# Full-partition Pool set-up and a reordered wait in the row-gather loop of a windowed GNN kernel

A Trainium2 kernel in raw Bass, reviewed for correctness before it was run.

## The reference

~~~python
import numpy as np
import jax
import jax.numpy as jnp
def _softmax(x, axis=-1):
    return jax.nn.softmax(x, axis=axis)
def _gelu(x):
    return jax.nn.gelu(x, approximate=True)
def _silu(x):
    return jax.nn.silu(x)
def _sigmoid(x):
    return jax.nn.sigmoid(x)
def _layernorm(x, axis=-1, eps=1e-05):
    m = jnp.mean(x, axis=axis, keepdims=True)
    v = jnp.var(x, axis=axis, keepdims=True)
    return (x - m) / jnp.sqrt(v + eps)
def _scatter_add(tgt, idx, src, axis=0):
    return tgt.at[idx].add(src)
def _segment_sum(src, seg, n):
    return jax.ops.segment_sum(src, seg, n)
kernel_name = 'mk_gnn_preln_d1_gnn_r32_a0715b'
def setup_inputs(seed: int=0):
    np.random.seed(seed)
    _w = jnp.asarray
    def _rec_inputs():
        import jax
        import jax.numpy as jnp
        _gk = jax.random.key(seed)
        x = -0.0009044 + 1 * jax.random.normal(jax.random.fold_in(_gk, 1), (3125, 16), jnp.float32)
        _s = jax.random.randint(jax.random.fold_in(_gk, 2), (50000,), 0, 3125, jnp.int32)
        _d = jax.random.randint(jax.random.fold_in(_gk, 3), (50000,), 0, 3125, jnp.int32)
        _loop = jnp.arange(3125, dtype=jnp.int32)
        src = jnp.concatenate([_s, _d, _loop])
        dst = jnp.concatenate([_d, _s, _loop])
        _o = jnp.argsort(dst, stable=True)
        src = src[_o]
        dst = dst[_o]
        edge_attr_64 = -2.32664e-05 + 0.999985 * jax.random.normal(jax.random.fold_in(_gk, 12), (103125, 64), jnp.float32)
        edge_weight1 = jax.random.uniform(jax.random.fold_in(_gk, 13), (103125, 1), jnp.float32, 0.0, 1)
        return (x, src, dst, edge_attr_64, edge_weight1)
    x, src, dst, edge_attr_64, edge_weight1 = _rec_inputs()
    def _L0_gnn_setup():
        import jax, jax.numpy as jnp
        import numpy as np
        N_NODES = 3125
        N_EDGES = 200000
        H = 16
        RF_DIM = 64
        key = jax.random.key(seed)
        ks = jax.random.split(key, 7)
        feat = jax.random.normal(ks[0], (N_NODES, H), dtype=jnp.float32)
        review_feat = jax.random.normal(ks[1], (N_EDGES, RF_DIM), dtype=jnp.float32)
        edge_w = jax.random.uniform(ks[2], (N_EDGES, 1), dtype=jnp.float32)
        src_idx = jax.random.randint(ks[3], (N_EDGES,), 0, N_NODES, dtype=jnp.int32)
        dst_idx = jax.random.randint(ks[4], (N_EDGES,), 0, N_NODES, dtype=jnp.int32)
        b1 = float(np.sqrt(6.0 / (H + H)))
        W_node = jax.random.uniform(ks[5], (H, H), minval=-b1, maxval=b1, dtype=jnp.float32)
        b2 = float(np.sqrt(6.0 / (H + RF_DIM)))
        W_review = jax.random.uniform(ks[6], (H, RF_DIM), minval=-b2, maxval=b2, dtype=jnp.float32)
        return {'feat': feat, 'review_feat': review_feat, 'edge_w': edge_w, 'src_idx': src_idx, 'dst_idx': dst_idx, 'W_node': W_node, 'W_review': W_review}
    _L0_gnn_all = _L0_gnn_setup()
    _L0_gnn_in = {k: v for k, v in _L0_gnn_all.items() if k in ('W_node', 'W_review')}
    del _L0_gnn_all
    return {'x': x, 'src': src, 'dst': dst, 'edge_attr_64': edge_attr_64, 'edge_weight1': edge_weight1, 'L0_gnn_W_node': _L0_gnn_in['W_node'], 'L0_gnn_W_review': _L0_gnn_in['W_review']}
def reference(x, src, dst, edge_attr_64, edge_weight1, L0_gnn_W_node, L0_gnn_W_review):
    import jax
    import jax.numpy as jnp
    def _L0_gnn_ref(feat, review_feat, edge_w, src_idx, dst_idx, W_node, W_review):
        import jax, jax.numpy as jnp
        import numpy as np
        N_NODES = 3125
        N_EDGES = 200000
        H = 16
        RF_DIM = 64
        h = feat @ W_node.T
        rf = review_feat @ W_review.T
        m = (h[src_idx] + rf) * edge_w
        rst = jax.ops.segment_sum(m, dst_idx, num_segments=N_NODES)
        return rst
    h = jnp.maximum(_layernorm(x, axis=-1), 0.0)
    x = x + _L0_gnn_ref(h, edge_attr_64, edge_weight1, src, dst, L0_gnn_W_node, L0_gnn_W_review)
    return x
_drawn_inputs = setup_inputs
def setup_inputs(seed=0):
    import zlib
    import numpy as np
    out = dict(_drawn_inputs(seed))
    spreads = {}
    factors = {}
    for name, (base, spread) in spreads.items():
        noise = np.random.default_rng([zlib.crc32(name.encode()), seed]).standard_normal(out[name].shape)
        drawn = base * np.exp(spread * noise) if base else spread * noise
        out[name] = jnp.asarray(drawn.astype(out[name].dtype))
    for name, factor in factors.items():
        out[name] = (out[name] * factor).astype(out[name].dtype)
    return out
~~~

## The kernel before

This version failed with a data race:

~~~text
RaceCondition: Serialization hazard (Pool instruction with Q7 core 0 writing SBUF partitions 96-111 then Pool instruction with Q7 core 6 writing SBUF partitions 96-111): the earlier instruction is Pool instruction #5 and engine Pool is only synchronized with Pool instructions through #4 when the current instruction issues; two Q7 cores both reading, or both writing, the same 16 SBUF partitions at the same time can corrupt data and hang the Pool engine (seen on trn2 hardware). Make the Pool engine wait for the earlier instruction's completion before it issues the current one.
Earlier instruction:
I-349 :  PL Memset out=[dt.float32@xs_set+43008:[[448, 32], [1, 448]]] mode=Const constant=0  update:S[x_zeroed]++1
Current instruction:
I-350 :  PL Iota out=[dt.float32@lo_id_set:[[7, 128], [1, 7]]] pattern=[[1, 7]] base=0 channel_multiplier=7  update:S[constants]++1
~~~

~~~python
import concourse.bass as bass
from concourse import mybir
from contextlib import ExitStack
F32, F16, I32 = mybir.dt.float32, mybir.dt.float16, mybir.dt.int32
ALU = mybir.AluOpType
ACT = mybir.ActivationFunctionType
AX = mybir.AxisListType
P = 128
H = 16
F = 64
HALVES, GRP = 2, 4
TILES = HALVES * GRP
HALF = GRP * P
SC = HALVES * HALF
WIN = 64
BLK = 4
PARTS = 7
LO_ROWS = 112
SCALE = 4096.0
MASK = -16384.0
EPS = 1e-5
MATMUL, ROWS = "matmul", "rows"
KINDS = [MATMUL, ROWS, MATMUL, MATMUL, ROWS, MATMUL]
SETS = 2
PER = len(KINDS) // SETS
BANK = 512
def gnn_kernel(nc, x, src, dst, attr, weight, w_node, w_review, out):
    N, E = x.shape[0], attr.shape[0]
    NS = -(-E // SC)
    OVER = NS * SC - E
    STEP = SC * N // E
    HSTEP = (STEP + 1) // 2
    LEAD = (WIN - HSTEP) // 2 - 1
    FULL = NS // len(KINDS)
    REST = KINDS[:NS - FULL * len(KINDS)]
    COLS = max((NS - 1) * STEP + HSTEP + WIN, LEAD + N)
    NODES_P = BLK * PARTS
    XP = N // NODES_P
    XR = N - XP * NODES_P
    OG = 25
    OP = N // OG
    BLOCKS = -(-N // BANK)
    assert OG * OP == N and XP < LO_ROWS and LO_ROWS * NODES_P >= N
    lo_dram = nc.dram_tensor("lo_dram", (NS, SC), F16, kind="Internal").ap()
    b_dram = nc.dram_tensor("b_dram", (NS, SC), F16, kind="Internal").ap()
    h_dram = nc.dram_tensor("h_dram", (N, H), F32, kind="Internal").ap()
    mm_slots = [j for j, kind in enumerate(KINDS) if kind == MATMUL]
    row_slots = [j for j, kind in enumerate(KINDS) if kind == ROWS]
    with ExitStack() as ctx:
        def sb(name, shape, dt):
            return ctx.enter_context(nc.sbuf_tensor(name, shape, dt))
        def pb(name, shape):
            return ctx.enter_context(nc.psum_tensor(name, shape, F32))
        def sem(name):
            return ctx.enter_context(nc.semaphore(name))
        ident = sb("ident", [P, P], F32)
        iota = sb("iota", [P, BANK], F32)
        base = sb("base", [P, NS, TILES], F32)
        lo_id = sb("lo_id", [P, PARTS], F32)
        ones = sb("ones", [P, 1], F32)
        src_row = sb("src_row", [NS, SC], I32)
        dst_row = sb("dst_row", [NS, SC], I32)
        w_row = sb("w_row", [NS, SC], F32)
        srcf_row = sb("srcf_row", [NS, SC], F32)
        dstf_row = sb("dstf_row", [NS, SC], F32)
        lo_int = sb("lo_int", [NS, SC], I32)
        b_int = sb("b_int", [NS, SC], I32)
        lo16 = sb("lo16", [NS, SC], F16)
        b16 = sb("b16", [NS, SC], F16)
        dst_w = sb("dst_w", [P, NS, 2, TILES], F32)
        src_t = sb("src_t", [P, NS, TILES], I32)
        xs = sb("xs", [P, NODES_P, H], F32)
        xc = sb("xc", [P, NODES_P, H], F32)
        sq = sb("sq", [P, NODES_P, H], F32)
        hn = sb("hn", [P, NODES_P, H], F32)
        hs = sb("hs", [P, NODES_P, H], F32)
        stat = sb("stat", [P, 5, NODES_P], F32)
        h_hi = sb("h_hi", [P, PARTS, BLK * H], F16)
        h_lo = sb("h_lo", [P, PARTS, BLK * H], F16)
        x_out = sb("x_out", [OP, OG * H], F32)
        w_cat = sb("w_cat", [H, P], F32)
        w_cat_t = sb("w_cat_t", [P, H], F32)
        V = sb("V", [P, len(KINDS), TILES, 2, F], F32)
        S = sb("S", [P, len(KINDS), TILES, WIN], F32)
        lo_bc = sb("lo_bc", [P, len(mm_slots), SC], F16)
        one_hot = sb("one_hot", [P, 2, PARTS, SC], F16)
        dst_w_now = sb("dst_w_now", [P, SETS, PER, 2, TILES], F32)
        src_now = sb("src_now", [P, len(row_slots), TILES], I32)
        agg = sb("agg", [P, COLS], F32)
        reach = sb("reach", [P, 4], F32)
        outside = sb("outside", [1, 1], I32)
        out_sb = sb("out_sb", [OP, OG * H], F32)
        S_gen = sb("S_gen", [P, TILES, BANK], F32)
        dst_gen = sb("dst_gen", [P, BLOCKS + 1, TILES], F32)
        picked = [pb(f"picked{q}", [P, TILES, BLK * H]) for q in range(len(mm_slots))]
        acc = [pb(f"acc{u}", [P, BANK]) for u in range(SETS)]
        turned = [pb(f"turned{c}", [P, GRP, P]) for c in range(HALVES)]
        x_loaded, w_loaded = sem("x_loaded"), sem("w_loaded")
        src_loaded, dst_loaded, weight_loaded = sem("src_loaded"), sem("dst_loaded"), sem("weight_loaded")
        x_zeroed, constants = sem("x_zeroed"), sem("constants")
        fills_done, bits_ready = sem("fills_done"), sem("bits_ready")
        std_ready, var_ready = sem("std_ready"), sem("var_ready")
        h_ready, h_stored, parts_ready = sem("h_ready"), sem("h_stored"), sem("parts_ready")
        lo_ready, lo_stored = sem("lo_ready"), sem("lo_stored")
        floats_ready, turns_done, turns_read = sem("floats_ready"), sem("turns_done"), sem("turns_read")
        tables_ready, rings_zeroed = sem("tables_ready"), sem("rings_zeroed")
        reach_ready, reach_summed, flag_ready = sem("reach_ready"), sem("reach_summed"), sem("flag_ready")
        wcat_turned, wcat_ready = sem("wcat_turned"), sem("wcat_ready")
        attr_loaded = [sem(f"attr_loaded{j}") for j in range(len(KINDS))]
        S_ready = [sem(f"S_ready{j}") for j in range(len(KINDS))]
        scattered = [sem(f"scattered{j}") for j in range(len(KINDS))]
        lo_loaded = [sem(f"lo_loaded{q}") for q in range(len(mm_slots))]
        onehot_ready = [sem(f"onehot_ready{q}") for q in range(len(mm_slots))]
        picked_ready = [sem(f"picked_ready{q}") for q in range(len(mm_slots))]
        relu_done = [sem(f"relu_done{q}") for q in range(len(mm_slots))]
        dstw_staged = [sem(f"dstw_staged{u}") for u in range(SETS)]
        src_staged = [sem(f"src_staged{r}") for r in range(len(row_slots))]
        rows_fetched = [sem(f"rows_fetched{r}") for r in range(len(row_slots))]
        acc_added = [sem(f"acc_added{u}") for u in range(SETS)]
        dve_step = sem("dve_step")
        gen_step, gen_attr, gen_src, gen_rows = sem("gen_step"), sem("gen_attr"), sem("gen_src"), sem("gen_rows")
        gen_dst, gen_S, gen_acc, gen_added = sem("gen_dst"), sem("gen_S"), sem("gen_acc"), sem("gen_added")
        projected, out_ready, out_stored = sem("projected"), sem("out_ready"), sem("out_stored")
        def wait(eng, s, value):
            if not isinstance(value, int) or value > 0:
                eng.wait_ge(s, value)
        def rounds(eng, body):
            body(0, KINDS)
            with eng.Fori(1, FULL) as i:
                body(i, KINDS)
            body(FULL, REST)
        def edge_start(s):
            if isinstance(s, int):
                return min(s * SC, E - SC)
            return s * SC
        def superchunks(eng, body):
            with eng.Fori(0, NS - 1) as s:
                body(s, s * SC)
            body(NS - 1, E - SC)
        def load_rows(eng, row, flat, done):
            whole = flat[0:(NS - 1) * SC].rearrange("(s e) -> s e", e=SC)
            cut = (NS - 1) // 16 * 16
            eng.dma_start(row[0:cut, :], whole[0:cut, :]).then_inc(done, 16)
            eng.dma_start(row[cut:NS - 1, :], whole[cut:NS - 1, :]).then_inc(done, 16)
            eng.dma_start(row[NS - 1:NS, :], flat[E - SC:E].rearrange("(s e) -> s e", e=SC)).then_inc(done, 16)
        def load_attr(eng, j, first, done):
            for c in range(HALVES):
                eng.dma_start(V[:, j, c * GRP:(c + 1) * GRP, 0, :],
                              attr[bass.ds(first + c * HALF, HALF), :].rearrange("(p g) f -> p g f", g=GRP)
                              ).then_inc(done, 16)
        block = ctx.enter_context(nc.Block())
        @block.sync
        def _(sp):
            load_rows(sp, src_row, src, src_loaded)
            sp.dma_start(x_out[:, :], x.rearrange("(p j) d -> p (j d)", j=OG)).then_inc(w_loaded, 16)
            sp.dma_start(w_cat[:, 0:F], w_review).then_inc(w_loaded, 16)
            for b in range(BLK):
                sp.dma_start(w_cat[:, F + b * H:F + (b + 1) * H], w_node).then_inc(w_loaded, 16)
            sp.wait_ge(lo_ready, 2)
            sp.dma_start(lo_dram, lo16[:, :]).then_inc(lo_stored, 16)
            sp.dma_start(b_dram, b16[:, :]).then_inc(lo_stored, 16)
            def prefetch(i, kinds):
                for j, kind in enumerate(kinds):
                    s = i * len(KINDS) + j
                    u, q, r = j // PER, kinds[:j].count(MATMUL), kinds[:j].count(ROWS)
                    if j % PER == 0:
                        if isinstance(i, int) and i == 0 and j == 0:
                            sp.wait_ge(tables_ready, 1)
                        n = min(PER, len(kinds) - j)
                        wait(sp, S_ready[(u + 1) * PER - 1], i)
                        sp.dma_start(dst_w_now[:, u, 0:n, :, :].rearrange("p s k t -> p (s k t)"),
                                     dst_w[:, bass.ds(s, n), :, :].rearrange("p s k t -> p (s k t)")
                                     ).then_inc(dstw_staged[u], 16)
                    if kind == ROWS:
                        wait(sp, rows_fetched[r], i * (16 * TILES))
                        sp.dma_start(src_now[:, r, :], src_t[:, bass.ds(s, 1), :].rearrange("p s t -> p (s t)")
                                     ).then_inc(src_staged[r], 16)
                    else:
                        if isinstance(i, int) and i == 0 and j == 0:
                            sp.wait_ge(lo_stored, 32)
                        wait(sp, onehot_ready[q], i)
                        sp.dma_start(lo_bc[0:LO_ROWS, q, :],
                                     lo_dram[bass.ds(s, 1), :].to_broadcast([LO_ROWS, SC])
                                     ).then_inc(lo_loaded[q], 16)
                        sp.dma_start(lo_bc[LO_ROWS:P, q, :],
                                     b_dram[bass.ds(s, 1), :].to_broadcast([P - LO_ROWS, SC])
                                     ).then_inc(lo_loaded[q], 16)
                    wait(sp, scattered[j], i)
                    load_attr(sp, j, edge_start(s), attr_loaded[j])
            rounds(sp, prefetch)
            sp.wait_ge(flag_ready, 1)
            with sp.If(sp.value_load(outside[0:1, 0:1], min_val=0, max_val=P) > 0):
                def load_again(s, start):
                    sp.wait_ge(gen_added, s * BLOCKS + 1)
                    load_attr(sp, 1, start, gen_attr)
                    sp.dma_start(src_now[:, 0, :], src_t[:, bass.ds(s, 1), :].rearrange("p s t -> p (s t)")
                                 ).then_inc(gen_src, 16)
                    sp.dma_start(dst_w_now[:, 0, 0, :, :].rearrange("p k t -> p (k t)"),
                                 dst_w[:, bass.ds(s, 1), :, :].rearrange("p s k t -> p (s k t)")
                                 ).then_inc(gen_dst, 16)
                superchunks(sp, load_again)
            sp.wait_ge(out_ready, 1)
            sp.dma_start(out.rearrange("(p j) d -> p (j d)", j=OG), out_sb[:, :]).then_inc(out_stored, 16)
            sp.wait_ge(out_stored, 16)
        @block.gpsimd
        def _(pool):
            nc.gpsimd.memset(xs[96:P, :, :], 0.0).then_inc(x_zeroed, 1)
            nc.gpsimd.iota(lo_id[:, :], [[1, PARTS]], base=0, channel_multiplier=PARTS,
                           allow_small_or_imprecise_dtypes=True).then_inc(constants, 1)
            nc.gpsimd.memset(ident[:, :], 1.0).then_inc(fills_done, 1)
            nc.gpsimd.memset(h_hi[96:P, :, :], 0.0).then_inc(fills_done, 1)
            pool.wait_ge(fills_done, 2)
            nc.gpsimd.memset(h_hi[96:P, 0, :], MASK).then_inc(fills_done, 1)
            nc.gpsimd.affine_select(out=ident[:, :], in_=ident[:, :], compare_op=ALU.is_equal, fill=0.0, base=0,
                                    pattern=[[-1, P]], channel_multiplier=1).then_inc(constants, 1)
            pool.wait_ge(fills_done, 3)
            masks = h_hi[96:P, 0, :].rearrange("p (b d) -> p b d", b=BLK)
            nc.gpsimd.affine_select(out=masks, in_=masks, compare_op=ALU.not_equal, fill=0.0, base=96 - LO_ROWS,
                                    pattern=[[-1, BLK], [0, H]], channel_multiplier=1).then_inc(constants, 1)
            nc.gpsimd.memset(h_lo[96:P, :, :], 0.0).then_inc(constants, 1)
            nc.gpsimd.iota(iota[:, :], [[1, BANK]], base=0, channel_multiplier=0,
                           allow_small_or_imprecise_dtypes=True).then_inc(constants, 1)
            nc.gpsimd.iota(base[:, :, :], [[STEP, NS], [HSTEP, HALVES], [0, GRP]], base=-LEAD, channel_multiplier=0,
                           allow_small_or_imprecise_dtypes=True).then_inc(constants, 1)
            nc.gpsimd.memset(ones[:, :], 1.0).then_inc(constants, 1)
            for j in row_slots:
                nc.gpsimd.memset(V[:, j, :, 1, H:F], 0.0).then_inc(rings_zeroed, 1)
            def fetch_rows(i, kinds):
                for j, kind in enumerate(kinds):
                    if kind == ROWS:
                        r = kinds[:j].count(ROWS)
                        wait(pool, scattered[j], i)
                        pool.wait_ge(src_staged[r], (i + 1) * 16)
                        pool.wait_ge(h_stored, 32)
                        for t in range(TILES):
                            pool.indirect_dma_start(V[:, j, t, 1, 0:H], None, h_dram,
                                                    bass.IndirectOffsetOnAxis(src_now[:, r, t:t + 1], 0)
                                                    ).then_inc(rows_fetched[r], 16)
            rounds(pool, fetch_rows)
            pool.wait_ge(flag_ready, 1)
            with pool.If(pool.value_load(outside[0:1, 0:1], min_val=0, max_val=P) > 0):
                def fetch_again(s, start):
                    pool.wait_ge(gen_added, s * BLOCKS + 1)
                    pool.wait_ge(gen_src, (s + 1) * 16)
                    pool.wait_ge(h_stored, 32)
                    for t in range(TILES):
                        pool.indirect_dma_start(V[:, 1, t, 1, 0:H], None, h_dram,
                                                bass.IndirectOffsetOnAxis(src_now[:, 0, t:t + 1], 0)
                                                ).then_inc(gen_rows, 16)
                superchunks(pool, fetch_again)
        @block.scalar
        def _(act):
            act.wait_ge(x_zeroed, 1)
            act.dma_start(xs[0:XP, :, :].rearrange("p n d -> p (n d)"),
                          x[0:XP * NODES_P, :].rearrange("(p n) d -> p (n d)", n=NODES_P)).then_inc(x_loaded, 16)
            act.dma_start(xs[XP:XP + 1, 0:XR, :].rearrange("p n d -> p (n d)"),
                          x[XP * NODES_P:N, :].rearrange("(p n) d -> p (n d)", n=XR)).then_inc(x_loaded, 16)
            load_rows(act, dst_row, dst, dst_loaded)
            load_rows(act, w_row, weight.rearrange("e one -> (e one)"), weight_loaded)
            act.wait_ge(src_loaded, 48)
            nc.scalar.activation(srcf_row[:, :], src_row[:, :], ACT.Copy).then_inc(floats_ready, 1)
            act.wait_ge(dst_loaded, 48)
            nc.scalar.activation(dstf_row[:, :], dst_row[:, :], ACT.Copy).then_inc(floats_ready, 1)
            act.wait_ge(var_ready, 1)
            nc.scalar.activation(stat[0:LO_ROWS, 3, :], stat[0:LO_ROWS, 2, :], ACT.Sqrt).then_inc(std_ready, 1)
            act.wait_ge(h_ready, 1)
            act.dma_start(h_dram[0:XP * NODES_P, :].rearrange("(p n) d -> p (n d)", n=NODES_P),
                          hn[0:XP, :, :].rearrange("p n d -> p (n d)")).then_inc(h_stored, 16)
            act.dma_start(h_dram[XP * NODES_P:N, :].rearrange("(p n) d -> p (n d)", n=XR),
                          hn[XP:XP + 1, 0:XR, :].rearrange("p n d -> p (n d)")).then_inc(h_stored, 16)
            def relu(i, kinds):
                for j, kind in enumerate(kinds):
                    if kind == MATMUL:
                        q = kinds[:j].count(MATMUL)
                        wait(act, scattered[j], i)
                        act.wait_ge(picked_ready[q], i + 1)
                        nc.scalar.activation(V[:, j, :, 1, :], picked[q][:, :, :], ACT.Relu,
                                             scale=1.0 / SCALE).then_inc(relu_done[q], 1)
            rounds(act, relu)
        @block.vector
        def _(dve):
            def tile_order(a):
                return a.rearrange("s (c p g) -> s c g p", c=HALVES, g=GRP)
            def in_order(a):
                return a.rearrange("s (c g p) -> s c g p", c=HALVES, g=GRP)
            dve.wait_ge(src_loaded, 48)
            nc.vector.tensor_scalar(lo_int[:, :], src_row[:, :], 2, None,
                                    ALU.logical_shift_right).then_inc(bits_ready, 1)
            nc.vector.tensor_scalar(b_int[:, :], src_row[:, :], BLK - 1, None, ALU.bitwise_and).then_inc(bits_ready, 1)
            dve.wait_ge(bits_ready, 2)
            for c in range(HALVES):
                last = nc.vector.tensor_copy(in_order(lo16[:, :])[:, c], tile_order(lo_int[:, :])[:, c])
            last.then_inc(lo_ready, 1)
            for c in range(HALVES):
                last = nc.vector.tensor_scalar(in_order(b16[:, :])[:, c], tile_order(b_int[:, :])[:, c], float(PARTS),
                                               float(PARTS * LO_ROWS), ALU.mult, ALU.add)
            last.then_inc(lo_ready, 1)
            step = [0]
            def link(ins):
                step[0] += 1
                ins.then_inc(dve_step, 1)
                dve.wait_ge(dve_step, step[0])
            L = LO_ROWS
            rows = [L, NODES_P, H]
            dve.wait_ge(x_loaded, 32)
            link(nc.vector.tensor_reduce(stat[0:L, 0, :], xs[0:L], AX.X, ALU.add))
            link(nc.vector.tensor_scalar(stat[0:L, 1, :], stat[0:L, 0, :], 1.0 / H, None, ALU.mult))
            link(nc.vector.tensor_tensor(xc[0:L], xs[0:L], stat[0:L, 1, :].unsqueeze(2).to_broadcast(rows), ALU.subtract))
            link(nc.vector.tensor_tensor(sq[0:L], xc[0:L], xc[0:L], ALU.mult))
            link(nc.vector.tensor_reduce(stat[0:L, 0, :], sq[0:L], AX.X, ALU.add))
            nc.vector.tensor_scalar(stat[0:L, 2, :], stat[0:L, 0, :], 1.0 / H, EPS, ALU.mult, ALU.add).then_inc(var_ready, 1)
            dve.wait_ge(std_ready, 1)
            link(nc.vector.reciprocal(stat[0:L, 4, :], stat[0:L, 3, :]))
            link(nc.vector.tensor_tensor(xc[0:L], xc[0:L], stat[0:L, 4, :].unsqueeze(2).to_broadcast(rows), ALU.mult))
            nc.vector.tensor_scalar(hn[0:L], xc[0:L], 0.0, None, ALU.max).then_inc(h_ready, 1)
            link(nc.vector.tensor_scalar(hs[0:L], xc[0:L], 0.0, SCALE, ALU.max, ALU.mult))
            dve.wait_ge(constants, 7)
            hi = h_hi[0:L].rearrange("p k (b d) -> p (k b) d", b=BLK)
            lo = h_lo[0:L].rearrange("p k (b d) -> p (k b) d", b=BLK)
            link(nc.vector.tensor_copy(hi, hs[0:L]))
            nc.vector.tensor_tensor(lo, hs[0:L], hi, ALU.subtract).then_inc(parts_ready, 1)
            turns = 0
            for what in ("dst", "weight", "src"):
                for c in range(HALVES):
                    turns += 1
                    dve.wait_ge(turns_done, turns)
                    got = turned[c][:, :, 0:NS]
                    tiles = slice(c * GRP, (c + 1) * GRP)
                    if what == "dst":
                        nc.vector.tensor_tensor(dst_w[:, :, 0, tiles].rearrange("p s t -> p t s"), got,
                                                base[:, :, tiles].rearrange("p s t -> p t s"),
                                                ALU.subtract).then_inc(turns_read, 1)
                    elif what == "weight":
                        nc.vector.tensor_copy(dst_w[:, :, 1, tiles].rearrange("p s t -> p t s"), got).then_inc(turns_read, 1)
                    else:
                        nc.vector.tensor_copy(src_t[:, :, tiles].rearrange("p s t -> p t s"), got).then_inc(turns_read, 1)
            dve.wait_ge(turns_read, 6)
            for g in range(GRP):
                last = nc.vector.memset(dst_w[0:(OVER - g + GRP - 1) // GRP, NS - 1, 1, g:g + 1], 0.0)
            last.then_inc(tables_ready, 1)
            dve.wait_ge(wcat_turned, 1)
            nc.vector.tensor_copy(w_cat_t[:, :], turned[0][:, 0, 0:H]).then_inc(wcat_ready, 1)
            link(nc.vector.memset(agg[:, :], 0.0))
            def add_acc(i, u, n):
                first = i * (len(KINDS) * STEP) + u * PER * STEP
                width = (n - 1) * STEP + HSTEP + WIN
                for j in range(u * PER, u * PER + n):
                    dve.wait_ge(scattered[j], i + 1)
                wait(dve, acc_added[1 - u], i + u)
                here = agg[:, bass.ds(first, width)]
                nc.vector.tensor_tensor(here, here, acc[u][:, 0:width], ALU.add).then_inc(acc_added[u], 1)
            def make(i, kinds):
                for j, kind in enumerate(kinds):
                    u = j // PER
                    if kind == MATMUL:
                        q = kinds[:j].count(MATMUL)
                        dve.wait_ge(lo_loaded[q], (i + 1) * 32)
                        if q >= 2:
                            dve.wait_ge(picked_ready[q - 2], i + 1)
                        else:
                            wait(dve, picked_ready[q + 2], i)
                        for k in range(PARTS):
                            last = nc.vector.tensor_scalar(one_hot[:, q % 2, k, :], lo_bc[:, q, :], lo_id[:, k:k + 1],
                                                           None, ALU.is_equal)
                        last.then_inc(onehot_ready[q], 1)
                    if j % PER == 0:
                        dve.wait_ge(dstw_staged[u], (i + 1) * 16)
                    wait(dve, scattered[j], i)
                    for t in range(TILES):
                        last = nc.vector.tensor_scalar(S[:, j, t, :], iota[:, 0:WIN], dst_w_now[:, u, j % PER, 0, t:t + 1],
                                                       dst_w_now[:, u, j % PER, 1, t:t + 1], ALU.is_equal, ALU.mult)
                    last.then_inc(S_ready[j], 1)
                    if j == PER - 1 and not (isinstance(i, int) and i == 0):
                        add_acc(i - 1, SETS - 1, PER)
                add_acc(i, 0, PER)
            rounds(dve, make)
            add_acc(FULL, 1, len(REST) - PER)
            where = dst_w[:, :, 0, :]
            nc.vector.tensor_reduce(reach[:, 0:1], where, AX.XY, ALU.max).then_inc(reach_ready, 1)
            nc.vector.tensor_reduce(reach[:, 1:2], where, AX.XY, ALU.min).then_inc(reach_ready, 1)
            dve.wait_ge(reach_ready, 2)
            nc.vector.tensor_scalar(reach[:, 2:3], reach[:, 0:1], WIN - 0.5, None, ALU.is_gt).then_inc(reach_ready, 1)
            dve.wait_ge(reach_ready, 3)
            nc.vector.scalar_tensor_tensor(reach[:, 3:4], reach[:, 1:2], -0.5, reach[:, 2:3], ALU.is_lt,
                                           ALU.max).then_inc(reach_ready, 1)
            dve.wait_ge(reach_summed, 1)
            nc.vector.tensor_copy(outside[:, :], turned[1][0:1, 0, 0:1]).then_inc(flag_ready, 1)
            dve.wait_ge(flag_ready, 1)
            dve.wait_ge(acc_added[0], FULL + 1)
            dve.wait_ge(acc_added[1], FULL + 1)
            with dve.If(dve.value_load(outside[0:1, 0:1], min_val=0, max_val=P) > 0):
                nc.vector.memset(agg[:, :], 0.0).then_inc(gen_added, 1)
                def sum_again(s, start):
                    dve.wait_ge(gen_dst, (s + 1) * 16)
                    nc.vector.tensor_tensor(dst_gen[:, BLOCKS, :], dst_w_now[:, 0, 0, 0, :],
                                            base[:, bass.ds(s, 1), :].rearrange("p s t -> p (s t)"),
                                            ALU.add).then_inc(gen_step, 1)
                    dve.wait_ge(gen_step, s * (BLOCKS + 1) + 1)
                    for b in range(BLOCKS):
                        nc.vector.tensor_scalar(dst_gen[:, b, :], dst_gen[:, BLOCKS, :], float(b * BANK), None,
                                                ALU.subtract).then_inc(gen_step, 1)
                    dve.wait_ge(gen_step, s * (BLOCKS + 1) + (BLOCKS + 1))
                    for b in range(BLOCKS):
                        width = min(BANK, N - b * BANK)
                        for t in range(TILES):
                            last = nc.vector.tensor_scalar(S_gen[:, t, 0:width], iota[:, 0:width], dst_gen[:, b, t:t + 1],
                                                           dst_w_now[:, 0, 0, 1, t:t + 1], ALU.is_equal, ALU.mult)
                        last.then_inc(gen_S, 1)
                        dve.wait_ge(gen_acc, s * BLOCKS + (b + 1))
                        dve.wait_ge(gen_added, s * BLOCKS + (b + 1))
                        here = agg[:, LEAD + b * BANK:LEAD + b * BANK + width]
                        nc.vector.tensor_tensor(here, here, acc[0][:, 0:width], ALU.add).then_inc(gen_added, 1)
                superchunks(dve, sum_again)
            dve.wait_ge(projected, 1)
            nc.vector.tensor_tensor(out_sb[:, :], turned[0][0:OP, :, :].rearrange("p a b -> p (a b)")[:, 0:OG * H],
                                    x_out[:, :], ALU.add).then_inc(out_ready, 1)
        @block.tensor
        def _(pe):
            pe.wait_ge(constants, 7)
            turns = 0
            for what, row in (("dst", dstf_row), ("weight", w_row), ("src", srcf_row)):
                if what == "dst":
                    pe.wait_ge(floats_ready, 2)
                if what == "weight":
                    pe.wait_ge(weight_loaded, 48)
                edges = row[:, :].rearrange("s (c p g) -> s c g p", c=HALVES, g=GRP)
                for c in range(HALVES):
                    wait(pe, turns_read, turns - 1)
                    turns += 1
                    for g in range(GRP):
                        last = nc.tensor.transpose(turned[c][:, g, 0:NS], edges[:, c, g, :], ident[0:NS, 0:NS])
                    last.then_inc(turns_done, 1)
            pe.wait_ge(turns_read, 6)
            pe.wait_ge(w_loaded, 96)
            nc.tensor.transpose(turned[0][:, 0, 0:H], w_cat[:, :], ident[0:H, 0:H]).then_inc(wcat_turned, 1)
            def pick(i, q):
                pe.wait_ge(onehot_ready[q], i + 1)
                wait(pe, relu_done[q], i)
                for t in range(TILES):
                    for k in range(PARTS):
                        edges = one_hot[:, q % 2, k, t * P:(t + 1) * P]
                        nc.tensor.matmul(picked[q][:, t, :], edges, h_hi[:, k, :], start=(k == 0), stop=False)
                        last = nc.tensor.matmul(picked[q][:, t, :], edges, h_lo[:, k, :], start=False,
                                                stop=(k == PARTS - 1))
                last.then_inc(picked_ready[q], 1)
            def scatter(i, j, kinds, first, last_of_set):
                u, q, r = j // PER, kinds[:j].count(MATMUL), kinds[:j].count(ROWS)
                if first:
                    wait(pe, acc_added[u], i)
                pe.wait_ge(attr_loaded[j], (i + 1) * (16 * HALVES))
                pe.wait_ge(S_ready[j], i + 1)
                if kinds[j] == MATMUL:
                    pe.wait_ge(relu_done[q], i + 1)
                else:
                    pe.wait_ge(rows_fetched[r], (i + 1) * (16 * TILES))
                for t in range(TILES):
                    at = (j % PER) * STEP + (t // GRP) * HSTEP
                    last = nc.tensor.matmul(acc[u][:, at:at + WIN], V[:, j, t, :, :].rearrange("p a f -> p (a f)"), S[:, j, t, :],
                                            start=first and t == 0, stop=last_of_set and t == TILES - 1,
                                            skip_group_check=True)
                last.then_inc(scattered[j], 1)
            pe.wait_ge(parts_ready, 1)
            pe.wait_ge(rings_zeroed, len(row_slots))
            def products(i, kinds):
                pick(i, 0)
                if not (isinstance(i, int) and i == 0):
                    scatter(i - 1, 5, KINDS, False, True)
                pick(i, 1)
                scatter(i, 0, kinds, True, False)
                scatter(i, 1, kinds, False, False)
                pick(i, 2)
                scatter(i, 2, kinds, False, True)
                if len(kinds) == len(KINDS):
                    pick(i, 3)
                    scatter(i, 3, kinds, True, False)
                    scatter(i, 4, kinds, False, False)
                else:
                    scatter(i, 4, kinds, True, False)
                    scatter(i, 3, kinds, False, True)
            rounds(pe, products)
            pe.wait_ge(reach_ready, 4)
            nc.tensor.matmul(turned[1][0:1, 0, 0:1], reach[:, 3:4], ones[:, :], start=True, stop=True).then_inc(reach_summed, 1)
            for u in range(SETS):
                pe.wait_ge(acc_added[u], FULL + 1)
            pe.wait_ge(flag_ready, 1)
            with pe.If(pe.value_load(outside[0:1, 0:1], min_val=0, max_val=P) > 0):
                def scatter_again(s, start):
                    pe.wait_ge(gen_attr, (s + 1) * (16 * HALVES))
                    pe.wait_ge(gen_rows, (s + 1) * (16 * TILES))
                    for b in range(BLOCKS):
                        width = min(BANK, N - b * BANK)
                        pe.wait_ge(gen_S, s * BLOCKS + (b + 1))
                        pe.wait_ge(gen_added, s * BLOCKS + (b + 1))
                        for t in range(TILES):
                            last = nc.tensor.matmul(acc[0][:, 0:width], V[:, 1, t, :, :].rearrange("p a f -> p (a f)"), S_gen[:, t, 0:width],
                                                    start=(t == 0), stop=(t == TILES - 1))
                        last.then_inc(gen_acc, 1)
                superchunks(pe, scatter_again)
                pe.wait_ge(gen_added, NS * BLOCKS + 1)
            pe.wait_ge(wcat_ready, 1)
            flat = turned[0][:, :, :].rearrange("p a b -> p (a b)")
            nodes = agg[:, LEAD:LEAD + N].rearrange("r (p j) -> r j p", j=OG)
            for j in range(OG):
                last = nc.tensor.matmul(flat[0:OP, j * H:(j + 1) * H], nodes[:, j, :], w_cat_t[:, :], start=True, stop=True)
            last.then_inc(projected, 1)
def build(nc, *args):
    gnn_kernel(nc, *args)
_INS = ['x','src','dst','edge_attr_64','edge_weight1','L0_gnn_W_node','L0_gnn_W_review']
_OUTS = [((3125, 16), 'float32')]
def kernel(**inputs):
    import numpy as _np
    import concourse.bacc as _bacc
    from concourse import mybir as _mybir
    from concourse.bass_utils import run_bass_kernel_spmd as _run
    nc = _bacc.Bacc("TRN2", target_bir_lowering=False, num_devices=1)
    arrays, args = {}, []
    for name in _INS:
        a = _np.ascontiguousarray(inputs[name])
        arrays[f"in_{name}_dram"] = a
        args.append(nc.dram_tensor(f"in_{name}_dram", a.shape, _mybir.dt.from_np(a.dtype), kind="ExternalInput").ap())
    for i, (shape, dtype) in enumerate(_OUTS):
        dt = _mybir.dt.from_np(_np.dtype(dtype))
        args.append(nc.dram_tensor(f"out_{i}_dram", shape, dt, kind="ExternalOutput").ap())
    build(nc, *args)
    r = _run(nc, [arrays], core_ids=[0])
    got = tuple(r.results[0][f"out_{i}_dram"] for i in range(len(_OUTS)))
    return got[0]
~~~

## The change

The Pool set-up instructions that covered only partitions 96 to 127 now cover all 128, so each Q7 core works on the same sixteen partitions in every Pool instruction. Each affected tile is cleared or masked in full, and the vector engine or a DMA then overwrites the rows that carry data. In the gather loop, the wait for the stored node features moves ahead of the loop. Each fetch now begins with a small semaphore increment after its staging waits.

~~~diff
--- before.py
+++ after.py
@@ -116,9 +116,9 @@
         dstw_staged = [sem(f"dstw_staged{u}") for u in range(SETS)]
         src_staged = [sem(f"src_staged{r}") for r in range(len(row_slots))]
         rows_fetched = [sem(f"rows_fetched{r}") for r in range(len(row_slots))]
         acc_added = [sem(f"acc_added{u}") for u in range(SETS)]
-        dve_step = sem("dve_step")
+        dve_step, fetches_begun = sem("dve_step"), sem("fetches_begun")
         gen_step, gen_attr, gen_src, gen_rows = sem("gen_step"), sem("gen_attr"), sem("gen_src"), sem("gen_rows")
         gen_dst, gen_S, gen_acc, gen_added = sem("gen_dst"), sem("gen_S"), sem("gen_acc"), sem("gen_added")
         projected, out_ready, out_stored = sem("projected"), sem("out_ready"), sem("out_stored")
         def wait(eng, s, value):
@@ -203,22 +203,22 @@
             sp.dma_start(out.rearrange("(p j) d -> p (j d)", j=OG), out_sb[:, :]).then_inc(out_stored, 16)
             sp.wait_ge(out_stored, 16)
         @block.gpsimd
         def _(pool):
-            nc.gpsimd.memset(xs[96:P, :, :], 0.0).then_inc(x_zeroed, 1)
+            nc.gpsimd.memset(xs[:, :, :], 0.0).then_inc(x_zeroed, 1)
             nc.gpsimd.iota(lo_id[:, :], [[1, PARTS]], base=0, channel_multiplier=PARTS,
                            allow_small_or_imprecise_dtypes=True).then_inc(constants, 1)
             nc.gpsimd.memset(ident[:, :], 1.0).then_inc(fills_done, 1)
-            nc.gpsimd.memset(h_hi[96:P, :, :], 0.0).then_inc(fills_done, 1)
+            nc.gpsimd.memset(h_hi[:, 1:PARTS, :], 0.0).then_inc(fills_done, 1)
             pool.wait_ge(fills_done, 2)
-            nc.gpsimd.memset(h_hi[96:P, 0, :], MASK).then_inc(fills_done, 1)
+            nc.gpsimd.memset(h_hi[:, 0, :], MASK).then_inc(fills_done, 1)
             nc.gpsimd.affine_select(out=ident[:, :], in_=ident[:, :], compare_op=ALU.is_equal, fill=0.0, base=0,
                                     pattern=[[-1, P]], channel_multiplier=1).then_inc(constants, 1)
             pool.wait_ge(fills_done, 3)
-            masks = h_hi[96:P, 0, :].rearrange("p (b d) -> p b d", b=BLK)
-            nc.gpsimd.affine_select(out=masks, in_=masks, compare_op=ALU.not_equal, fill=0.0, base=96 - LO_ROWS,
+            masks = h_hi[:, 0, :].rearrange("p (b d) -> p b d", b=BLK)
+            nc.gpsimd.affine_select(out=masks, in_=masks, compare_op=ALU.not_equal, fill=0.0, base=-LO_ROWS,
                                     pattern=[[-1, BLK], [0, H]], channel_multiplier=1).then_inc(constants, 1)
-            nc.gpsimd.memset(h_lo[96:P, :, :], 0.0).then_inc(constants, 1)
+            nc.gpsimd.memset(h_lo[:, :, :], 0.0).then_inc(constants, 1)
             nc.gpsimd.iota(iota[:, :], [[1, BANK]], base=0, channel_multiplier=0,
                            allow_small_or_imprecise_dtypes=True).then_inc(constants, 1)
             nc.gpsimd.iota(base[:, :, :], [[STEP, NS], [HSTEP, HALVES], [0, GRP]], base=-LEAD, channel_multiplier=0,
                            allow_small_or_imprecise_dtypes=True).then_inc(constants, 1)
@@ -230,20 +230,21 @@
                     if kind == ROWS:
                         r = kinds[:j].count(ROWS)
                         wait(pool, scattered[j], i)
                         pool.wait_ge(src_staged[r], (i + 1) * 16)
-                        pool.wait_ge(h_stored, 32)
+                        pool.sem_inc(fetches_begun, 1)
                         for t in range(TILES):
                             pool.indirect_dma_start(V[:, j, t, 1, 0:H], None, h_dram,
                                                     bass.IndirectOffsetOnAxis(src_now[:, r, t:t + 1], 0)
                                                     ).then_inc(rows_fetched[r], 16)
+            pool.wait_ge(h_stored, 32)
             rounds(pool, fetch_rows)
             pool.wait_ge(flag_ready, 1)
             with pool.If(pool.value_load(outside[0:1, 0:1], min_val=0, max_val=P) > 0):
                 def fetch_again(s, start):
                     pool.wait_ge(gen_added, s * BLOCKS + 1)
                     pool.wait_ge(gen_src, (s + 1) * 16)
-                    pool.wait_ge(h_stored, 32)
+                    pool.sem_inc(fetches_begun, 1)
                     for t in range(TILES):
                         pool.indirect_dma_start(V[:, 1, t, 1, 0:H], None, h_dram,
                                                 bass.IndirectOffsetOnAxis(src_now[:, 0, t:t + 1], 0)
                                                 ).then_inc(gen_rows, 16)
~~~

## The check

The check is the build for the chip, then a run in the instruction-level simulator with its race detector on. The run must end, and the outputs must be finite and agree with the reference within bounds. The ways it can end:

A. it passes
B. a data race: two accesses to the same memory (SBUF, PSUM or DRAM) that nothing orders, a PSUM bank conflict among them
C. a semaphore race: a wait that different increments can meet, or an increment or clear that is not ordered with a wait and can change what the wait sees
D. deadlock or hang: instructions wait on each other for ever, whether the build finds the cycle, the simulator stops, or the run times out
E. NaN or inf turns up in an output or on the way
F. wrong values: finite, but they differ from the reference by more than the check allows
G. a read of memory that was never written or still holds another tile's data, or an access out of bounds
H. the build refuses the kernel: no space, an operand or instruction that the hardware rules do not allow, or a check of the builder such as low-precision accumulation
I. the chip stops the program with an error

## The review, before the run

**Pool against Pool.** The earlier failure paired a 32-partition memset, in which core 0 wrote partitions 96-111, with a 128-partition iota, in which core 6 wrote them. The Trainium skill's "GPSIMD Engine Reference" says core k owns partitions 16k to 16k+15 and that consecutive Pool instructions are no barrier between cores.
- Every Pool memset, iota and affine_select now starts at partition 0 and spans 128: `xs`, `lo_id`, `ident`, `h_hi` twice, `masks`, `h_lo`, `iota`, `base`, `ones` and the two `V[:, j, :, 1, H:F]` memsets. Each core meets only its own partitions.
- Read-after-write inside Pool is still covered. `pool.wait_ge(fills_done, 2)` precedes the select on `ident`, and `fills_done, 3` precedes the select on `masks`.

**Wider writes against other engines.**
- `xs`: both loads follow `act.wait_ge(x_zeroed, 1)`. XP = 111 and XR = 17, so row 111, nodes 17 to 27, keeps zeros. DVE reads `xs[0:112]` after `x_loaded` 32.
- - `h_hi`, `h_lo`: Pool now also fills rows 0-95, and DVE overwrites rows 0-111. DVE first passes `dve.wait_ge(constants, 7)`. The increments are lo_id, ident select, mask select, h_lo, iota, base and ones, which is seven. The two `h_hi` memsets precede the mask select, the third of them, through `fills_done`.
- PE reads both tiles after `parts_ready`.

**Mask values.** The select now tests p - 112 - b, so row 112+b gets zero in block b and -16384 elsewhere, as before. `b16` holds 784 + 7b, which equals `lo_id` = 7p + k only at p = 112+b, k = 0. A normalised row of 16 is at most √15, so a scaled feature is at most about 15863. Relu therefore removes every masked block. Rows 116-127 hold MASK but are never selected.

**Hoisted wait.** `pool.wait_ge(h_stored, 32)` now precedes `rounds(pool, fetch_rows)`, and the total of two DMAs is 32. ACT stores after `h_ready`, which needs only `x_zeroed` from Pool, so there is no cycle. Later fetches inherit the order, just as SP waits once for `lo_stored`.

**`fetches_begun`.** It is incremented 34 times, plus 101 in the fallback, and nothing waits on it. The kernel has about 81 semaphores.

**Gather ring.** Eight DMAs add 128 to `rows_fetched[r]` per trip, and PE waits for (i+1)·128. The next trip's DMAs wait for `scattered[j]`, so only the full total meets the wait. SP rewrites `src_now` after i·128. The ring memsets touch columns 16-63 and the gathers columns 0-15, so their bytes are disjoint.

**Loop counts.** NS = 101, FULL = 16 and REST has five entries. `acc_added[0]` and `acc_added[1]` both end at 17, matching FULL + 1. DVE's `add_acc(i - 1, 1, PER)` comes after `one_hot` 0 of round i, so PE can reach `scatter(i - 1, 5)`. No cycle was found there or in the short last round.

**PSUM.** Four `picked`, two `acc` and two `turned` make eight banks. `acc` starts once per set, and its overlapping windows cover columns 0 to 141 (0 to 110 in the last set). The Trainium skill's "PSUM — Partial Sum Buffer" says a start clears bits over the bank, not data. That suits both the overlapping windows and the sequential groups in `picked`. Readers and writers of each bank are ordered by semaphores such as `relu_done`, `acc_added` and `turns_read`.

**Windows.** STEP = 31, HSTEP = 16 and LEAD = 23. Cumulative-degree noise is about 5 nodes against a margin above 20, so the fallback should not run. The duplicated 299 edges of the last superchunk get zero weight in 75, 75, 75 and 74 rows.

**Space and numerics.** SBUF use is about 163 KiB per partition. The two-part fp16 split keeps about 22 bits.

**Least trusted.** The `pool.sem_inc(fetches_begun, 1)` line and the indirect DMAs behind it deserve the least trust. Pool never waits for its own `rings_zeroed` memsets before the first gather, so a checker that also models descriptor generation by Q7 cores could object. The skill page on DMA places the rings on the output partitions of cores 0 and 1, so those writes should stay on the owning cores. The last Pool instructions that read SBUF are already ordered through `constants`, `tables_ready` and `src_staged`.

A 82%, B 6%, C 2%, D 3%, E 1%, F 2%, G 1%, H 2%, I 1%.

Forecast: A

## The result

The version passed the check.

## Why

**Pool set-up.** The earlier run decides this point. It paired I-349, `Memset out=[dt.float32@xs_set+43008:[[448, 32], [1, 448]]]`, in which core 0 wrote partitions 96-111, with an iota over 128 partitions, in which core 6 wrote them. So the simulator appears to hand out cores in order from the operand's first partition, and instructions that start at 96 and at 0 then disagree on the owner of partitions 96-111.

After the change every Pool memset, iota and affine_select starts at partition 0 and spans 128. `nc.gpsimd.memset(xs[:, :, :], 0.0)` and the iota on `lo_id` then give each core the same sixteen partitions, with no wait between them. Widening only the named memset would have been a small slip. `h_hi[96:P, :, :]` followed the 128-partition memset of `ident` with no wait between, and `h_lo[96:P, :, :]` came just before the iota on `iota`. Both have the shape of the reported hazard. That half-way version was not run.

**Wider writes.** The zeroing of `xs` now covers every row that ACT loads, and `act.wait_ge(x_zeroed, 1)` stands before both loads. Without it the memset could have wiped loaded rows. Pool also fills rows 0-111 of `h_hi` and `h_lo`, which DVE rewrites after `dve.wait_ge(constants, 7)`. Seven instructions increment `constants`. The `h_hi` memsets do not, but `pool.wait_ge(fills_done, 3)` puts them before the mask select, which does. PE reads after `parts_ready`.

**Mask base.** The partition index now counts from 0, so `base=-LO_ROWS` replaces `96 - LO_ROWS`. Row 112+b is zero in block b and -16384 in the other blocks. Keeping -16 would have cleared the blocks of rows 16-19, which DVE then overwrites, and left rows 112-115 at MASK throughout. A scaled feature is at most about 15863, so Relu would have turned every picked feature into zero. The result would have been finite wrong values (not run).

**Hoisted wait.** `h_dram` is written once, by two DMAs that add 32 to `h_stored`, and is never rewritten. One `pool.wait_ge(h_stored, 32)` before `rounds(pool, fetch_rows)` therefore covers every later gather on that engine, the fallback included. The stores need `h_ready`, whose chain needs `x_zeroed` from Pool and no gather. A wait placed above the memset of `xs` would have closed a cycle.

**Gather loop.** Each trip still waits for `src_staged[r]`, and each trip after the first for `scattered[j]`, before its eight DMAs, so PE's `(i + 1) * (16 * TILES)` is met only by the full total. `fetches_begun` rises 34 times in 17 rounds of two row slots, and nothing waits on it.

**Not settled.** No run has the Pool widening without the gather-loop edit, so whether that edit, or `pool.sem_inc(fetches_begun, 1)` within it, was needed is unknown. Nothing printed shows whether the fallback branch was entered. By the window arithmetic it should not have been, so its waits and its own `sem_inc` are supported by reading only.

## On a chip

The failure message says that the hazard between cores was seen on trn2 hardware, but on this point the pass shows only that the simulator's own division of partitions among cores raises no conflict now. Whether the chip divides a Pool instruction from its first partition in the same way, and whether the fallback behaves there, stays open. This rests on the printed message and the code; no chip run is shown.

## The review in hindsight

The forecast was right. The deciding step was to list every Pool memset, iota and affine_select and find that each "now starts at partition 0 and spans 128", instead of checking only the pair in the message. Recomputing the mask as p - 112 - b and recounting the seven increments of `constants` closed two of the places where widening could have broken the numbers or the ordering; the check of `x_zeroed` before the `xs` loads closed another.

There is a real looseness in the Pool argument. The review quotes that core k owns partitions 16k to 16k+15, yet the sentence before it reports core 0 writing partitions 96-111. Under a fixed ownership rule the old memset would have used core 6 and raised no hazard. The message fits a detector in which the core follows the operand's start partition. The review's check of start and span agrees with that, but it never states it, and its remark that descriptor ring writes "should stay on the owning cores" leans on the fixed rule.

The figure of about 5 nodes of noise against the window margin was given without its working. One standard deviation at the middle is sqrt(100000 · 0.25) ≈ 158 edges, and 158 / 33 ≈ 4.8 nodes, so the figure holds. The margin "above 20" does not hold for the last superchunk: its edges start at `E - SC`, near node 3094, while its base is 3100 - 23 = 3077, which leaves about 17. The noise there is only about one node, so the conclusion stands.

## What to carry to other kernels

When two Pool instructions, adjacent or not, have no wait on the earlier one's completion between them, compare their start partitions and partition counts, because the detector appears to assign Q7 cores from the operand's first partition. Check every such pair, since the report here named a single one. When a set-up write is widened to remove such a hazard, recompute any index pattern that counted from the old start, and confirm that every engine which overwrites the added rows waits for the write.
